# A change to a kernel

A Trainium2 kernel in raw Bass. Each change is traced through the code before it is run; then its result is given, and at the end why.

## The kernel

This version passes the check below. Parts that the changes do not touch are left out, as marked.

~~~python
import concourse.bass as bass
from concourse import mybir
from contextlib import ExitStack
F32 = mybir.dt.float32
I32 = mybir.dt.int32
U32 = mybir.dt.uint32
ALU = mybir.AluOpType
ACT = mybir.ActivationFunctionType
AX_X = mybir.AxisListType.X
AX_XY = mybir.AxisListType.XY
P = 128
C = 128
H = W = 56
S = H * W
GROUPS, CG, TAPS = 4, 32, 9
HP = H + 2
PATCHES = HP * HP
NPATCH = (PATCHES + P - 1) // P
SUB = 64
NSUB = S // SUB
SAMPLES = GROUPS // 2 * TAPS
BAND_ROWS = 8
BAND = BAND_ROWS * W
NBAND = H // BAND_ROWS
BAND_SUBS = BAND // SUB
PARAMS = GROUPS // 2 * TAPS * 3
NBLK = (S + P - 1) // P
A = 16
ROWS8 = P // A
CHUNK = 1024
E = 64
K_TOP = 8
HID = 512
EPS = 1e-5
GATHER_SLOTS = 4
PIECE = 3
X1_SLOTS = 10
TANH_SLOTS = 8
PLACES = 4
FLOOR_MAGIC = 8388608.0
RSQRT_MAGIC = 1597463007.0 - 2.0 ** 30 - 2.0 ** 22
def blk_rows(k):
    return min(P, S - k * P)
def patch_rows(i):
    return min(P, PATCHES - i * P)
def chunks_of(k):
    tiles = k + 1
    n = -(-tiles * P // CHUNK)
    cuts = [tiles * i // n for i in range(n + 1)]
    return [list(range(cuts[i], cuts[i + 1])) for i in range(n)]
def chunk_width(tiles):
    return sum(blk_rows(j) for j in tiles)
EARLY = 5
FRONT = 10072
class Views:
    def __init__(self, tensor, at=0):
        self.tensor, self.at = tensor, at
    def take(self, size):
        self.at += size
        return self.tensor[:, self.at - size:self.at]
def key_column(odd, k):
    return (EARLY * P + S) - k * P - blk_rows(k) if odd else k * P
def value_place(odd, k):
    return NBLK + EARLY - 1 - k if odd else k
def x1_place(odd, k):
    return ((NBLK if odd else 0) + k) % X1_SLOTS
def column_in_chunk(odd, tiles, j):
    return key_column(odd, j) - key_column(odd, tiles[-1] if odd else tiles[0])
ROW_T = 28
ROW_P = S // ROW_T
TURNS = ROW_T // 4
PER = 4
STEPS = E // PER
LATE_SLOTS = 4
SLOTS_AT = (19600, 15504, 11408, 7312)
ROUTE_AT = (2.0, 5.0, 8.0, 11.0)
EXPERT_GAP = .2
COMBINE_GAP = 1.0
LOW = -3.0e38
CUT = 448
CHUNK_INDEX = {}
UNIT_INDEX = {}
GROUP_INDEX = {}
QUAD_INDEX = {}
def group_units(k, place):
    cols = blk_rows(k) // 32
    return [place * cols + col for col in range(cols)]
# ... lines 88 to 96 left out
CHUNKS, UNITS, QUADS = len(CHUNK_INDEX), len(UNIT_INDEX), len(QUAD_INDEX)
GROUPS_SCORED = len(GROUP_INDEX)
def group_of(k, c, s):
    return k, c, s // (blk_rows(k) // 32)
UNIT_GROUP = [GROUP_INDEX[group_of(*u)] for u in UNIT_INDEX]
SLOT_OF = [0, 1, 2, 3] * 10 + [0, 1, 2] * 3
def gather_slot(t):
    return SLOT_OF[t]
SLOT_USES = [sum(gather_slot(t) == b for t in range(NSUB)) for b in range(GATHER_SLOTS)]
def slot_use(t):
    return sum(gather_slot(u) == gather_slot(t) for u in range(t))
def last_user(t):
    for u in range(t - 1, t - NSUB - 1, -1):
        if gather_slot(u % NSUB) == gather_slot(t):
            return u
DUE_BLOCKS = 24.6
EARLY_BANKS = 4
CHAIN_URGENT = 2
SAMPLE_URGENT = 1
READY = 1.3
SHARE = (1.75, 8, 33)
CHAIN_BEGIN = 0.8
HANDOFF = 0.1
DMA_US = 2.3
TABLE_US = 1.3
GATHER_US = 1.25
CHAIN = ("turn", "mix", "turn_mid", "hidden", "mlp_out", "turn_norm", "keys")
CHAIN_AT = (.0, .1, .27, .37, .5, .75, .85)
LATE_SIDE = ("u_turn", "u_pool", "u_last", "e_hid", "e_turn", "e_out", "c_mix")
LATE_SP = ("u_in", "u_out", "u_tokens", "w_in", "w_out", "e_store", "c_expert", "c_in", "c_x", "c_store", "w2_in", "l_in",
           "l_w", "l_store", "l_save")
SIDE = ("image_in", "project_in", "patches", "conv", "offsets", "route", "logits") + LATE_SIDE
SIDE_READER = {"conv": "act"}
FIRST = ("image_in", "project_in", "patches")
LASTS = {
    ("pe", "image_in"): .7, ("pe", "project_in"): 1.9, ("pe", "patches"): .7, ("pe", "conv"): 9.0, ("pe", "offsets"): 1.8,
    ("pe", "turn"): .35, ("pe", "mix"): 1.2, ("pe", "turn_mid"): .35, ("pe", "hidden"): 1.9, ("pe", "mlp_out"): 1.7,
    ("pe", "turn_norm"): .35, ("pe", "keys"): .9, ("pe", "route"): .35, ("pe", "logits"): .45,
    ("dve", "image_in"): .7, ("dve", "project_in"): .7, ("dve", "patches"): .8, ("dve", "offsets"): 4.7, ("dve", "weights"): 3.0,
# ... lines 136 to 151 left out
    what = step[0]
    if (engine, what) in LASTS:
# ... lines 154 to 169 left out
def due_times():
    due = {}
    for g in range(NBAND):
        due["image_in", g] = g + .2 - DUE_BLOCKS
        due["project_in", g] = g + .7 - DUE_BLOCKS
        last = (g + 1) * BAND_SUBS / 2 - .2 - DUE_BLOCKS if g < NBAND - 1 else -.75
        due["conv", g], due["offsets", g], due["weights", g] = last, last + .2, last + .5
    for t in range(NPATCH):
        due["patches", t] = 7 + t * .26 - DUE_BLOCKS
    free = 3.0
    for k in range(NBLK):
        due["x_in", k] = k - .02
        begin, pace = k + CHAIN_BEGIN, 1
        due["sample", 2 * k] = k - SAMPLE_URGENT
        if 2 * k + 1 < NSUB:
            due["sample", 2 * k + 1] = k + .5 - SAMPLE_URGENT
        else:
            begin, pace = k + .46, .75
        for name, at in zip(CHAIN, CHAIN_AT):
            due[name, k] = begin + pace * at - CHAIN_URGENT
        begin = max(free, begin + READY)
        span = max(.4, (SHARE[0] * (k + 1) + SHARE[1]) / SHARE[2] * blk_rows(k) / P)
        units = [u for u in UNIT_INDEX if u[0] == k]
        d = span / len(units)
        for i, u in enumerate(units):
            due["unit", *u] = begin + d * i
            due["score", *group_of(*u)] = begin + d * i
        for c, tiles in enumerate(chunks_of(k)):
            end = begin + d * (blk_rows(k) // ROWS8) * (c + 1)
            due["exp", k, c] = end
            due["mask", k] = end + .02
            for q in range(-(-len(tiles) // 4) + 1):
                due["values", k, c, q] = end + .05 + .05 * q
        due["finish", k], due["route", k], due["logits", k] = end + .2, end + .3, end + .4
        free = begin + span
    return due
def needs():
    out = {}
    def at(age, engine, what, *place):
        return age, engine, (what, *place)
    def before(engine, what, i, count, ring=1):
        return at(0, engine, what, i - ring) if i >= ring else at(1, engine, what, count - 1)
    quads = list(QUAD_INDEX)
    units = list(UNIT_INDEX)
    chunks = list(CHUNK_INDEX)
    for g in range(NBAND):
        used = at(1, "dve", "sample", (g + 1) * BAND_SUBS - 1)
        out["sp", ("image_in", g)] = [before("pe", "image_in", g, NBAND, 2), at(1, "dve", "sample", 2 * g)]
        out["pe", ("image_in", g)] = [at(0, "sp", "image_in", g), at(1, "pe", "conv", NBAND - 1)]
        out["dve", ("image_in", g)] = [at(0, "pe", "image_in", g)]
        out["pe", ("project_in", g)] = [at(0, "dve", "image_in", g), at(1, "pe", "patches", NPATCH - 1)]
        out["dve", ("project_in", g)] = [at(0, "pe", "project_in", g)]
        out["pe", ("conv", g)] = [at(0, "dve", "image_in", min(g + 1, NBAND - 1)), used,
                                  before("pe", "offsets", g, NBAND)]
        out["act", ("conv", g)] = [at(0, "pe", "conv", g)]
        out["pe", ("offsets", g)] = [at(0, "act", "conv", g), before("dve", "weights", g, NBAND)]
        out["dve", ("offsets", g)] = [at(0, "pe", "offsets", g)]
        out["act", ("offsets", g)] = [at(0, "dve", "offsets", g)]
# ... lines 228 to 234 left out
        last = last_user(t)
# ... lines 236 to 241 left out
        last = (k, len(chunks_of(k)) - 1)
# ... lines 243 to 298 left out
    for engine, step in list(out):
        if (engine, step[0]) in kinds:
            out[engine, step].append((0, engine, kinds[engine, step[0]]))
        kinds[engine, step[0]] = step
    for engine, step in list(out):
# ... lines 304 to 306 left out
def simulate(need, due, todo, earlier=(), early=()):
# ... lines 308 to 313 left out
    side_free = True
# ... lines 315 to 317 left out
    def add(n, engine, step):
        ready[engine].append((due(n, step), n, step))
    def begin(n, engine, step, at, end):
        nonlocal serial
        events.append((end, serial, "free", engine, n, step))
        events.append((end + (DMA_US if engine in ("sp", "pool") else HANDOFF), serial + 1, "done", engine, n, step))
        serial += 2
    known = set(todo)
    for n, engine, step, at in earlier:
# ... lines 327 to 333 left out
    for n, engine, step in todo:
        before = {(n - age, e, s) for age, e, s in need.get((n, engine, step), need[engine, step])} & known
        waiting[n, engine, step] = len(before)
        for x in before:
            users.setdefault(x, []).append((n, engine, step))
        if not before:
            add(n, engine, step)
    while True:
# ... lines 342 to 368 left out
        now, _, what, e, n, step = event
        if what == "free":
            busy[e] = any(x[2] == "free" and x[3] == e for x in events)
        elif (n, step) in early:
            if e == "dve":
                banks[bank_of[n, step]] = True
        elif step[0] in SIDE and e == SIDE_READER.get(step[0], "dve"):
            side_free = True
        for x in users.get((n, e, step), ()):
            if (x[1] == e) == (what == "free"):
# ... lines 379 to 384 left out
def in_order(times):
    out = {}
    for (n, e, step), _ in sorted(times.items(), key=lambda x: (x[1], x[0][0])):
        out.setdefault(e, []).append((n, step))
    return out
def list_schedule(images=20):
    due, need = due_times(), needs()
    def due_of(n, step):
        return n * DUE_BLOCKS + due[step]
    times = simulate(need, due_of, [(n, e, s) for n in range(images) for e, s in need])
    for m in range(3, images - 3):
        start = times[m, "dve", ("sample", 0)]
        period = times[m + 1, "dve", ("sample", 0)] - start
        if all(abs(times[m + 1, e, s] - times[m, e, s] - period) < 1e-6 for e, s in need):
            return {(e, s): times[m, e, s] - start for e, s in need}, period
    raise ValueError("the images do not follow each other alike")
def late_steps(units):
    out, due = {}, {}
    def at(engine, what, *place):
        return 0, engine, (what, *place)
    def put(when, engine, step, *before):
        out[engine, step] = list(before)
        due[step] = when
    when = 0.0
    turns, last = ROW_T // 4, len(units) - 1
    front = [at("dve", "weights", NBAND - 1), at("pe", "conv", NBAND - 1), at("pe", "patches", NPATCH - 1),
             at("sp", "patches", NPATCH - 1), at("sp", "patches", NPATCH - 2), at("pe", "offsets", NBAND - 1)]
    for u, images in enumerate(units):
        when = max(when, ROUTE_AT[u])
# ... lines 414 to 500 left out
        for e, step in list(out):
# ... lines 502 to 506 left out
def first_order(schedule):
    times, period = schedule
    due = due_times()
    todo = [(n, e, s) for (e, s), t in times.items() for n in range(2) if n * period + t < period]
    read = {(n, s) for n, e, s in todo if e == SIDE_READER.get(s[0], "dve")}
    def due_of(n, step):
        if step[0] in SIDE and (n, step) not in read:
            return 4 * DUE_BLOCKS
        if n == 0 and step[0] in FIRST:
            return FIRST.index(step[0]) - 2 * DUE_BLOCKS
        return n * DUE_BLOCKS + due[step]
    need = needs()
    for t in range(NPATCH):
        need[0, "dve", ("patches", t)] = [(0, "pe", ("patches", t))] + [(0, "sp", ("patches", t - EARLY_BANKS))] * (t >= EARLY_BANKS) \
            + [(0, "dve", ("patches", t - 1))] * (t >= 1)
    return in_order(simulate(need, due_of, todo, early={(0, s) for n, e, s in todo if n == 0 and s[0] in FIRST}))
def last_order(schedule, images):
    times, period = schedule
    late, late_due = late_steps(units_of(images))
    due, need = {**due_times(), **late_due}, {**needs(), **late}
    def due_of(n, step):
        return n * DUE_BLOCKS + due[step]
    at = [(n, e, s, (n - (images - 1)) * period + t) for (e, s), t in times.items() for n in (images - 2, images - 1)]
    todo = [x[:3] for x in at if x[3] >= 0] + [(images - 1, e, s) for e, s in late]
    return in_order(simulate(need, due_of, todo, [x for x in at if x[3] < 0]))
def units_of(images):
    whole = list(range(images - 1))
    return [whole[i:i + 2] for i in range(0, len(whole), 2)]
def order_of(engine, schedule):
    times, period = schedule
    out = []
    for (e, step), t in times.items():
        if e == engine:
            age = int(t // period)
            if not -1 <= age <= 1:
                raise ValueError("a step is too far from its image")
            out.append((t - age * period, age, step))
    out.sort()
    return [(age, step) for _, age, step in out]
class Line:
    def __init__(self, sem, per_image, step=1):
        self.sem, self.per_image, self.step = sem, per_image, step
    @property
    def lead(self):
        return self.per_image * self.step
    def after(self, image, i):
        return image * self.lead + (self.lead + (i + 1) * self.step)
    def free(self, image, i, ring):
        return self.after(image, i - ring if i >= ring or self.per_image % ring == 0 else -1)
def network(nc, io, x2_d, xln2_d, logits_d, patches_d, chosen_d, expert_d, out, images):
    with ExitStack() as ctx:
        def sb(name, shape, dt=F32):
            return ctx.enter_context(nc.sbuf_tensor(name, shape, dt))
        def ps(name, shape):
            return ctx.enter_context(nc.psum_tensor(name, shape, F32))
        def sem(name):
            return ctx.enter_context(nc.semaphore(name))
        ident = sb("ident", [P, P])
# ... lines 565 to 567 left out
        base_index = sb("base_index", [P, SAMPLES])
        chan = sb("chan", [P, 6])
        dw = sb("dw", [P, TAPS])
        early = sb("early", [P, TAPS * C + 2 + C + 2 * PARAMS + PARAMS])
        views = Views(early)
        taps = views.take(TAPS * C).rearrange("p (t c) -> p t c", c=C)
        bn = views.take(2)
        w_in = views.take(C)
        w_par = views.take(2 * PARAMS).rearrange("p (h c) -> p h c", h=2)
        b_par = views.take(PARAMS)
        w_out = sb("w_out", [P, 2, C])
        w_fc1 = sb("w_fc1", [C, HID])
        w_fc2 = sb("w_fc2", [P, HID // P, C])
        rows = sb("rows", [1, 2 * C])
# ... lines 582 to 592 left out
        views = Views(pool_mem)
        x_band = views.take(2 * 4 * C)[:112].rearrange("p (b q c) -> p b q c", b=2, q=4)
        x_pad = views.take(HP * HP).rearrange("p (a b) -> p a b", b=HP)
        xp_flat = views.take(PATCHES + HP + 2)
        patch = views.take(2 * 4 * C).rearrange("p (b g c k) -> p b g c k", b=2, g=GROUPS, k=4)
        h_band = views.take(BAND)
        xy = views.take(BAND_SUBS * SAMPLES * 2).rearrange("p (t s a) -> p t s a", s=SAMPLES, a=2)
        cell = views.take(BAND_SUBS * SAMPLES * 2).rearrange("p (t s a) -> p t s a", s=SAMPLES, a=2)
        flat = views.take(BAND_SUBS * SAMPLES).rearrange("p (t s) -> p t s", s=SAMPLES)
        mask = views.take(BAND_SUBS * SAMPLES).rearrange("p (t s) -> p t s", s=SAMPLES)
# ... lines 603 to 605 left out
        views.at = FRONT
# ... lines 607 to 674 left out
        side_ps = ps("side_ps", [P, 512])
# ... lines 676 to 691 left out
        def line(name, per_image):
            return Line(sem(name), per_image)
        band_turned = line("band_turned", NBAND)
        band_copied = line("band_copied", NBAND)
        in_projected = line("in_projected", NBAND)
        in_copied = line("in_copied", NBAND)
        patch_turned = line("patch_turned", NPATCH)
        patch_ready = line("patch_ready", NPATCH)
        conv_done = line("conv_done", NBAND)
        h_ready = line("h_ready", NBAND)
        params_done = line("params_done", NBAND)
        index_ready = line("index_ready", NBAND)
        mask_shifted = line("mask_shifted", NBAND)
        mask_exp = line("mask_exp", NBAND)
        sampled = line("sampled", NSUB)
        y_turned = line("y_turned", NBLK)
        y_copied = line("y_copied", NBLK)
        mixed = line("mixed", NBLK)
        mid_ready = line("mid_ready", NBLK)
        mid_turned = line("mid_turned", NBLK)
# ... lines 712 to 791 left out
        last_added = sem("last_added")
        image_out = sem("image_out")
        schedule = list_schedule()
        side_uses_of = {age: sum(a == age and step[0] in SIDE and step[0] != "conv"
                                 for a, step in order_of("pe", schedule)) for age in (-1, 0, 1)}
        last_conv_of_period = [(age, step[1]) for age, step in order_of("pe", schedule) if step[0] == "conv"][-1]
        block = ctx.enter_context(nc.Block())
        firsts, lasts_ = first_order(schedule), last_order(schedule, images)
        early_steps = [step for n, step in firsts["pe"] if n == 0 and step[0] in FIRST]
        early_reads = [step for n, step in firsts["dve"] if n == 0 and step[0] in FIRST]
        early_bank = [score_ps[:, b // 2, b % 2 * 512:b % 2 * 512 + 512] for b in range(EARLY_BANKS)]
        def is_early(n):
            return isinstance(n, int) and n == 0
        def side_bank(n, step):
            return early_bank[early_steps.index(step) % EARLY_BANKS] if is_early(n) else side_ps[:]
        def early_outs(b):
            return 16 * ((NPATCH + EARLY_BANKS - 1 - b) // EARLY_BANKS)
        def walk(engine, name, task, begin=lambda n: None):
            def period(n, odd):
                begin(n)
                for age, step in order_of(name, schedule):
                    task(n - age, odd if age == 0 else not odd, step)
# ... lines 814 to 823 left out
        def _(sp):
# ... lines 825 to 835 left out
            def task(n, odd, name):
                what, i = (*name, 0)[:2]
                b = i % 2
                if what == "image_in":
                    sp.wait_ge(band_turned.sem, band_turned.free(n, i, 2))
                    sp.dma_start(x_band[:, b], io["x"][bass.ds(n * S + i * BAND, BAND), :]
                                 .rearrange("(q p) c -> p q c", p=112)).then_inc(x_band_in[b].sem, 16)
# ... lines 843 to 962 left out
            def load_first(s, first, done):
                sp.dma_start(first, io["weight1"][s * PER:(s + 1) * PER, :C, :].rearrange("e p h -> p e h")).then_inc(done, 16)
            def load_second(s, second, done):
                sp.dma_start(second, io["weight2"][s * PER:(s + 1) * PER, :HID, :]
                             .rearrange("e (p c) o -> p e (c o)", c=HID // P)).then_inc(done, 16)
            def load_experts(s, first, second, done):
                load_first(s, first, done)
                load_second(s, second, done)
# ... lines 971 to 975 left out
        def _(pool):
            def gathers(n, odd):
                if is_early(n):
                    for b in range(EARLY_BANKS):
                        pool.wait_ge(early_out[b], early_outs(b))
                        nc.gpsimd.sem_inc(pool_step, 1)
                else:
                    for ln in patches_out:
                        pool.wait_ge(ln.sem, ln.after(n, ln.per_image - 1))
                        nc.gpsimd.sem_inc(pool_step, 1)
                for t in range(NSUB):
                    g, tt = divmod(t, BAND_SUBS)
                    b = gather_slot(t)
                    if tt == 0:
                        pool.wait_ge(index_ready.sem, index_ready.after(n, g))
                        nc.gpsimd.sem_inc(pool_step, 1)
                    pool.wait_ge(sampled.sem, sampled.after(n, last_user(t)))
                    nc.gpsimd.sem_inc(pool_step, 1)
                    for j in range(SAMPLES):
                        at = tt * SAMPLES + j
                        pool.indirect_dma_start(
                            gathered[:, b, j * 4 * CG:(j + 1) * 4 * CG], None, patches_flat[int(odd)],
                            bass.IndirectOffsetOnAxis(ap=index[:, g, at:at + 1].bitcast(U32), axis=0),
                        ).then_inc(gather_done[b], 16)
            patches_flat = [d.rearrange("n (g k) -> (n g) k", g=GROUPS) for d in patches_d]
            gathers(0, False)
            if images > 2:
                with pool.Fori(1, images - 1, 2) as n:
                    gathers(n, True)
                    gathers(n + 1, False)
            gathers(images - 1, True)
        @block.vector
        def _(dve):
            v = nc.vector
            def settle():
                return v.drain()
            for ln in (band_copied, in_copied, patch_ready, index_ready, mask_shifted, sampled, y_copied, mid_ready,
                       mid_copied, norm_ready, norm_copied, keys_copied, masked, exp_copied, x2_ready, ln2_ready,
                       ln2_copied, logits_copied):
                v.sem_inc(ln.sem, ln.lead)
            v.sem_inc(side_read, len(early_steps))
            v.memset(x_pad[:], 0.0)
            v.memset(xp_flat[:], 0.0)
            v.memset(ones[:], 1.0)
            v.memset(y[:], 0.0)
            v.memset(values[:, :, C:C + 1], 1.0)
            settle()
            dve.wait_ge(consts_in, 16 * 22)
            for t in range(TAPS):
                v.tensor_scalar(taps[:, t], ident[:], dw[:, t:t + 1], None, ALU.mult)
            v.tensor_scalar(score_w[:], score_w[:], tiny[:, 1:2], None, ALU.mult)
            v.tensor_tensor(grid[:], grid[:], b_par[:, None, 0:2 * SAMPLES].to_broadcast([P, BAND_SUBS, 2 * SAMPLES]),
                            ALU.add)
# ... lines 1029 to 1033 left out
            def rsqrt(src, r):
                v.tensor_scalar(newton[:r, 0:1], src, EPS, -0.5, ALU.add, ALU.mult)
                settle()
                v.tensor_scalar(rstd[:r].bitcast(I32), newton[:r, 0:1].bitcast(I32), -0.5, RSQRT_MAGIC, ALU.mult, ALU.add)
                settle()
                for _ in range(3):
                    v.scalar_tensor_tensor(newton[:r, 1:2], rstd[:r], rstd[:r], newton[:r, 0:1], ALU.mult, ALU.mult)
                    settle()
                    v.scalar_tensor_tensor(rstd[:r], newton[:r, 1:2], 1.5, rstd[:r], ALU.add, ALU.mult)
                    settle()
            def moments(src, r):
                v.bn_stats(bst[:r], src)
                settle()
                v.bn_aggr(mv[:r], bst[:r])
                settle()
                rsqrt(mv[:r, 1:2], r)
# ... lines 1050 to 1053 left out
            settle().then_inc(consts_ready, 1)
            def wait(ln, image, i):
                dve.wait_ge(ln.sem, ln.after(image, i))
            def add_norm(src, out, residual, s, r):
                moments(src, r)
                v.scalar_tensor_tensor(ln_a[:r], src, mv[:r, 0:1], affine[:r, s], ALU.subtract, ALU.mult)
                v.tensor_tensor(ln_b[:r], residual, affine[:r, s + 1], ALU.add)
                settle()
            def task(n, odd, name):
                what, i = (*name, 0)[:2]
                b = i % 2
                if what == "image_in":
                    rs = slice(1 + i * BAND_ROWS, 1 + (i + 1) * BAND_ROWS)
                    wait(band_turned, n, i)
                    wait(conv_done, n, -1)
                    v.tensor_copy(x_pad[:, rs, 1:W + 1], side_bank(n, name)[:, :BAND].rearrange("p (a b) -> p a b", b=W))\
                        .then_inc(band_copied.sem, 1)
                    settle().then_inc(early_read if is_early(n) else side_read, 1)
                elif what == "project_in":
                    rs = slice(1 + i * BAND_ROWS, 1 + (i + 1) * BAND_ROWS)
                    wait(in_projected, n, i)
                    wait(patch_turned, n, -1)
                    v.tensor_scalar(xp_flat[:, :PATCHES].rearrange("p (a b) -> p a b", b=HP)[:, rs, 1:W + 1], side_bank(n, name)[:, :BAND].rearrange("p (a b) -> p a b", b=W),
                                    chan[:, 0:1], None, ALU.add)\
                        .then_inc(in_copied.sem, 1)
                    settle().then_inc(early_read if is_early(n) else side_read, 1)
                elif what == "patches":
                    wait(patch_turned, n, i)
                    if is_early(n):
                        if i >= EARLY_BANKS:
# ... lines 1084 to 1088 left out
                    v.tensor_copy(to[:patch_rows(i)].rearrange("p g c k -> p (g c) k"),
                                  side_bank(n, name)[:patch_rows(i)].rearrange("p (k a) -> p a k", k=4))\
                        .then_inc(patch_ready.sem, 1)
                    settle().then_inc(early_read if is_early(n) else side_read, 1)
                elif what == "offsets":
                    wait(params_done, n, i)
                    par = side_ps[:, :BAND_SUBS * PARAMS].rearrange("p (t c) -> p t c", c=PARAMS)
                    xyf = xy[:].rearrange("p t s a -> p t (s a)")
# ... lines 1097 to 1107 left out
                    v.tensor_scalar(xy[:], xy[:], float(HP - 1), 0.0, ALU.min, ALU.max)
                    settle().then_inc(mask_shifted.sem, 1)
                    v.tensor_scalar(cell[:], xy[:], FLOOR_MAGIC, FLOOR_MAGIC, ALU.add, ALU.subtract)
                    settle()
# ... lines 1112 to 1397 left out
            def add_bias(to, bank, s, of):
                part = slice(s * PER, (s + 1) * PER)
                v.tensor_tensor(to[:, :, part], bank.rearrange("p (c e r) -> p c e r", c=HID // P, e=PER)[:, :, :, of],
                                bias1[:, part].rearrange("p e c -> p c e").unsqueeze(3)
                                .to_broadcast([P, HID // P, PER, of.stop - of.start]), ALU.add)
            walk(dve, "dve", task)
        @block.scalar
        def _(act):
            for ln in (h_ready, mask_exp, gelu_done, tanh_done, exp_done):
                nc.scalar.sem_inc(ln.sem, ln.lead)
            act.wait_ge(consts_ready, 1)
            def wait(ln, image, i):
                act.wait_ge(ln.sem, ln.after(image, i))
            def task(n, odd, name):
                what, i = (*name, 0)[:2]
                if what == "conv":
                    wait(conv_done, n, i)
                    wait(params_done, n, i - 1)
                    nc.scalar.activation(h_band[:], side_ps[:, :BAND], ACT.Gelu, bias=bn[:, 1:2], scale=bn[:, 0:1])\
                        .then_inc(h_ready.sem, 1)
                elif what == "offsets":
                    wait(mask_shifted, n, i)
                    nc.scalar.activation(mask[:], mask[:], ACT.Exp).then_inc(mask_exp.sem, 1)
                elif what == "hidden":
# ... lines 1422 to 1428 left out
                elif what == "unit":
# ... lines 1430 to 1438 left out
                    nc.scalar.activation(tanh[:, ui % TANH_SLOTS, :w], key_rep[:, lo:lo + w], ACT.Tanh,
                                         bias=query[:, col:col + 1]).then_inc(tanh_done.sem, 1)
                elif what == "exp":
                    k, c = name[1:]
# ... lines 1443 to 1454 left out
                elif what == "e_gelu":
                    act.wait_ge(e_biased, STEPS)
                    nc.scalar.activation(pre, pre, ACT.Gelu).then_inc(e_act, 1)
                elif what == "l_exp":
                    act.wait_ge(last_top, 1)
                    nc.scalar.activation(score7, score7, ACT.Exp, bias=neg[:E], accum_out=total[:E, 0:1])
                    nc.scalar.drain().then_inc(last_prob, 1)
                elif what == "l_gelu":
                    act.wait_ge(last_biased, i + 1)
                    part = pre7[:, :, i * PER:(i + 1) * PER]
                    nc.scalar.activation(part, part, ACT.Gelu).then_inc(last_act, 1)
            walk(act, "act", task)
        @block.tensor
        def _(pe):
            mm = nc.tensor.matmul
            for ln in (band_turned, in_projected, patch_turned, conv_done, params_done, y_turned, mixed, mid_turned,
                       hid_done, mlp_done, norm_turned, keys_done, scored, exp_turned, quad_used, ln2_turned,
                       logits_done):
                nc.tensor.sem_inc(ln.sem, ln.lead)
            pe.wait_ge(consts_ready, 1)
            side_uses = []
            earlier_uses = []
            last_conv = []
            def wait(ln, image, i):
                pe.wait_ge(ln.sem, ln.after(image, i))
            def side_free():
                if last_conv:
                    wait(h_ready, *last_conv.pop())
                if side_uses or not (isinstance(earlier_uses[-1], int) and earlier_uses[-1] == 0):
                    pe.wait_ge(side_read, earlier_uses[-1] + len(side_uses))
                side_uses.append(1)
            def bank_free(n, step):
                if not is_early(n):
                    side_free()
                    return side_ps[:]
                at = early_steps.index(step)
                if at >= EARLY_BANKS:
                    pe.wait_ge(early_read, early_reads.index(early_steps[at - EARLY_BANKS]) + 1)
                return early_bank[at % EARLY_BANKS]
            def turn(out, src, r, cols=P):
                if r < P or cols < P:
                    nc.tensor.sem_inc(pe_step, 1)
                return mm(out, src, ident[:r, :r], is_transpose=True, start=True, stop=True)
            def task(n, odd, name):
                what, i = (*name, 0)[:2]
                b = i % 2
                if what == "image_in":
                    bank = bank_free(n, name)
                    pe.wait_ge(x_band_in[b].sem, x_band_in[b].after(n, i // 2))
                    for q in range(4):
                        last = turn(bank[:, q * 112:(q + 1) * 112], x_band[:, b, q], 112)
                    last.then_inc(band_turned.sem, 1)
                elif what == "project_in":
                    bank = bank_free(n, name)
                    wait(band_copied, n, i)
                    mm(bank[:, :BAND], w_in[:], x_pad[:, 1 + i * BAND_ROWS:1 + (i + 1) * BAND_ROWS, 1:W + 1],
                       start=True, stop=True).then_inc(in_projected.sem, 1)
                elif what == "patches":
                    bank = bank_free(n, name)
                    wait(in_copied, n, min(NBAND - 1, ((i * P + P + HP) // HP - 1) // BAND_ROWS))
                    for k in range(4):
                        dy, dx = divmod(k, 2)
                        at = i * P + dy * HP + dx
                        last = turn(bank[:patch_rows(i), k * C:(k + 1) * C], xp_flat[:, at:at + patch_rows(i)], P,
                                    patch_rows(i))
                    last.then_inc(patch_turned.sem, 1)
                elif what == "conv":
                    side_free()
                    wait(band_copied, n, min(i + 1, NBAND - 1))
                    for t in range(TAPS):
                        dy, dx = divmod(t, 3)
                        last = mm(side_ps[:, :BAND], taps[:, t],
                                  x_pad[:, i * BAND_ROWS + dy:(i + 1) * BAND_ROWS + dy, dx:dx + W],
                                  start=t == 0, stop=t == TAPS - 1)
                    last.then_inc(conv_done.sem, 1)
                    side_uses.pop()
                    last_conv.append((n, i))
                elif what == "offsets":
                    side_free()
                    wait(h_ready, n, i)
                    for t in range(BAND_SUBS):
                        for half in range(2):
                            last = mm(side_ps[half * SUB:(half + 1) * SUB, t * PARAMS:(t + 1) * PARAMS],
                                      h_band[:, t * SUB:(t + 1) * SUB], w_par[:, half], start=True, stop=True)
                    last.then_inc(params_done.sem, 1)
                elif what == "turn":
                    wait(sampled, n, min(2 * i + 1, NSUB - 1))
                    wait(keys_copied, n, i - 1)
                    turn(chain_ps[:, :P], y[:, b].rearrange("p a b -> p (a b)"), P).then_inc(y_turned.sem, 1)
                elif what == "mix":
                    r = blk_rows(i)
                    wait(y_copied, n, i)
                    last = mm(chain_ps[:r, :C], ones[:, :r], rows[:, :C], start=True, stop=False)
                    for s in range(r // SUB):
                        part = slice(s * SUB, (s + 1) * SUB)
                        for half in range(2):
                            last = mm(chain_ps[part, :C], chainT[part, half * SUB:(half + 1) * SUB], w_out[part, half],
                                      start=False, stop=half == 1)
                    last.then_inc(mixed.sem, 1)
                elif what == "turn_mid":
                    r = blk_rows(i)
                    wait(mid_ready, n, i)
                    turn(chain_ps[:, :r], mid[:r], r).then_inc(mid_turned.sem, 1)
                elif what == "hidden":
                    r = blk_rows(i)
# ... lines 1560 to 1622 left out
                elif what == "route":
                    r = blk_rows(i)
                    side_free()
                    wait(ln2_ready, n, i)
                    turn(side_ps[:, :r], xln2[:r, b], r).then_inc(ln2_turned.sem, 1)
                elif what == "logits":
                    r = blk_rows(i)
                    side_free()
                    wait(ln2_copied, n, i)
                    mm(side_ps[:E, :r], gate_w[:], xln2T[:, :r], start=True, stop=True).then_inc(logits_done.sem, 1)
                elif what[:2] == "l_":
                    last_task(name)
                else:
                    late_task(name)
            def begin(n):
                side_uses.clear()
                last_conv.clear()
                if isinstance(n, int) and n == 0:
                    earlier_uses.append(len(early_steps))
                else:
                    earlier_uses.append(n * sum(side_uses_of.values()) + (side_uses_of[-1] - side_uses_of[1]))
                    age, i = last_conv_of_period
                    last_conv.append((n - 1 - age, i))
            def expert_hidden(bank, first, s):
                for e in range(PER):
                    done = mm(bank[32 * e:32 * e + images, :], pooled[:, s * PER + e], first[:, e], start=True, stop=True)
                return done
            def expert_out(bank, second, act_, s, rows_):
                for c in range(HID // P):
                    for e in range(PER):
                        done = mm(bank[32 * e:32 * e + rows_, :C], act_[:, c, s * PER + e], second[:, e, c * C:(c + 1) * C],
                                  start=c == 0, stop=c == HID // P - 1)
                return done
            def late_task(name):
                what, i = (*name, 0)[:2]
                side_free()
                if what == "u_turn":
                    r = E * len(units[i])
                    pe.wait_ge(chosen_ready, i + 1)
                    for z in range(4):
                        last = turn(side_ps[:ROW_P, z * P:z * P + r], chosen[:r, 4 * name[2] + z::ROW_T], r, ROW_P)
                    last.then_inc(chosen_turned, 1)
                elif what == "u_pool":
                    j = i * TURNS + name[2]
                    pe.wait_ge(chosen_copied, j + 1)
                    pe.wait_ge(tokens_in[j % 2], 16 * sum(len(units[m // TURNS]) for m in range(j % 2, j + 1, 2)))
                    for z in range(4):
                        for h in range(len(units[i])):
                            last = mm(side_ps[h * E:(h + 1) * E, :C], chosenT[:, j % 2, z, h * E:(h + 1) * E],
                                      tokens[:, j % 2, h, z], start=z == 0, stop=z == 3)
                    last.then_inc(quad_pooled, 1)
                elif what == "u_last":
                    r = E * len(units[i])
                    pe.wait_ge(quad_added, TURNS * (i + 1))
                    turn(side_ps[:, :r], acc[:r], r).then_inc(pool_turned, 1)
                elif what == "e_hid":
                    pe.wait_ge(w_in_late[i % 3], 16 * (i // 3 + 1))
                    pe.wait_ge(pooled_ready, len(units))
                    expert_hidden(side_ps, w12[:, i % 3], i).then_inc(e_hidden, 1)
                elif what == "e_turn":
                    pe.wait_ge(e_copied, i + 1)
                    for c in range(HID // P):
                        last = turn(side_ps[:, c * P:(c + 1) * P], act1[:, i % 2, c::HID // P], P)
                    last.then_inc(e_turned, 1)
                elif what == "e_out":
                    j = STEPS + i
                    pe.wait_ge(w_in_late[j % 3], 16 * (j // 3 + 1))
                    pe.wait_ge(e_act, 1)
                    expert_out(side_ps, w12[:, j % 3], pre, i, images).then_inc(e_outed, 1)
                elif what == "c_mix":
                    pe.wait_ge(picked_in[i % 2], 16 * (i // 2 + 1))
                    pe.wait_ge(expert_ready, 1)
                    part = slice(i % 2 * E, (i % 2 + 1) * E)
                    for z in range(4):
                        last = mm(side_ps[:ROW_P, z * C:(z + 1) * C], picked[part, 4 * name[2] + z::ROW_T], expert[part, i],
                                  start=True, stop=True)
                    last.then_inc(c_mixed, 1)
# ... lines 1700 to 1748 left out
def last_use(index, i):
    if i < EARLY:
        return max(at for (k, *_), at in index.items() if k == i) - len(index)
    return -1
def row_group(k, s):
    cols = blk_rows(k) // 32
    return 4 * (s % cols) + s // cols
def last_quad_of_chunk(ci):
    k, c = [kc for kc, i in CHUNK_INDEX.items() if i == ci % CHUNKS][0]
    return QUAD_INDEX[k, c, -(-len(chunks_of(k)[c]) // 4) - 1] - (QUADS if ci < 0 else 0)
def column_runs(quad):
    whole = sum(blk_rows(j) == P for j in quad)
    runs = [((0, whole), P)] if whole else []
    return runs + [((z, z + 1), blk_rows(quad[z])) for z in range(whole, len(quad))]
def layout(inputs):
    import numpy as np
    def f(name):
        return np.asarray(inputs[name], dtype=np.float32)
    half, pos = np.divmod(np.arange(P), SUB)
    place = np.arange(BAND_SUBS)[None, :] * SUB + pos[:, None]
    tap = np.arange(SAMPLES) % TAPS
# ... lines 1770 to 1784 left out
    arrays = {
# ... lines 1786 to 1801 left out
        "affine": np.tile(np.stack([f("L0_conv_" + n) for n in affine])[None], (P, 1, 1)),
        "w_key": np.tile(w1[C:, None, :], (1, ROWS8, 1)),
        "w_q": np.tile(w1[:C, None, :], (1, ROWS8, 1)),
        "own_row": (np.arange(P)[:, None] // A == np.arange(P)[None, :] % ROWS8).astype(np.float32),
        "tiny": np.stack([np.tile(f("L1_attn_b1"), ROWS8), np.tile(f("L1_attn_w2")[:, 0], ROWS8),
                          np.tile(f("L1_attn_b2"), P)], 1),
# ... lines 1808 to 1813 left out
def program(nc, io, out, images):
    x2_d = nc.dram_tensor("x2_d", [images * S, C], F32, kind="Internal").ap()
    xln2_d = nc.dram_tensor("xln2_d", [images * S, C], F32, kind="Internal").ap()
    logits_d = nc.dram_tensor("logits_d", [images * E, S], F32, kind="Internal").ap()
    chosen_d = nc.dram_tensor("chosen_d", [(images - 1) * E, S], F32, kind="Internal").ap()
    patches_d = [nc.dram_tensor(f"patches_{parity}", [PATCHES, GROUPS * 4 * CG], F32, kind="Internal").ap()
                 for parity in ("even", "odd")]
    expert_d = nc.dram_tensor("expert_d", [E, images, C], F32, kind="Internal").ap()
    network(nc, io, x2_d, xln2_d, logits_d, patches_d, chosen_d, expert_d, out, images)
def kernel(**inputs):
    import numpy as np
    import concourse.bacc as bacc
    from concourse.bass_utils import run_bass_kernel_spmd as run
    images = inputs["x"].shape[0]
    arrays = layout(inputs)
    nc = bacc.Bacc("TRN2", target_bir_lowering=False, num_devices=1)
    io = {k: nc.dram_tensor(f"in_{k}", a.shape, F32, kind="ExternalInput").ap() for k, a in arrays.items()}
    out = nc.dram_tensor("out_x", (images * S, C), F32, kind="ExternalOutput").ap()
    program(nc, io, out, images)
    r = run(nc, [{f"in_{k}": a for k, a in arrays.items()}], core_ids=[0])
    return np.asarray(r.results[0]["out_x"]).reshape(inputs["x"].shape)
~~~

## The check

Each version is built for the chip and then run in the instruction-level simulator with its race detector on. The run must end, and the outputs must be finite and agree with the reference within bounds. A version can fail by a data race, a semaphore race, a deadlock, NaN or inf, wrong values, a read of memory that it has not written, or a refusal by the build. The simulator fills memory that was never written with NaN and refuses most reads of bytes that still belong to an earlier tile.

## Change 1, to the kernel above

~~~diff
--- before.py
+++ after.py
@@ -51,7 +51,7 @@
 def chunk_width(tiles):
     return sum(blk_rows(j) for j in tiles)
 EARLY = 5
-FRONT = 10072
+FRONT = 10520
 class Views:
     def __init__(self, tensor, at=0):
         self.tensor, self.at = tensor, at
@@ -72,7 +72,7 @@
 PER = 4
 STEPS = E // PER
 LATE_SLOTS = 4
-SLOTS_AT = (19600, 15504, 11408, 7312)
+SLOTS_AT = (20048, 15952, 11856, 7760)
 ROUTE_AT = (2.0, 5.0, 8.0, 11.0)
 EXPERT_GAP = .2
 COMBINE_GAP = 1.0
@@ -125,11 +125,10 @@
 LATE_SIDE = ("u_turn", "u_pool", "u_last", "e_hid", "e_turn", "e_out", "c_mix")
 LATE_SP = ("u_in", "u_out", "u_tokens", "w_in", "w_out", "e_store", "c_expert", "c_in", "c_x", "c_store", "w2_in", "l_in",
            "l_w", "l_store", "l_save")
-SIDE = ("image_in", "project_in", "patches", "conv", "offsets", "route", "logits") + LATE_SIDE
-SIDE_READER = {"conv": "act"}
+SIDE = ("image_in", "project_in", "patches", "offsets", "route", "logits") + LATE_SIDE
 FIRST = ("image_in", "project_in", "patches")
 LASTS = {
-    ("pe", "image_in"): .7, ("pe", "project_in"): 1.9, ("pe", "patches"): .7, ("pe", "conv"): 9.0, ("pe", "offsets"): 1.8,
+    ("pe", "image_in"): .7, ("pe", "project_in"): 1.9, ("pe", "patches"): .7, ("dve", "conv"): 5.7, ("pe", "offsets"): 1.8,
     ("pe", "turn"): .35, ("pe", "mix"): 1.2, ("pe", "turn_mid"): .35, ("pe", "hidden"): 1.9, ("pe", "mlp_out"): 1.7,
     ("pe", "turn_norm"): .35, ("pe", "keys"): .9, ("pe", "route"): .35, ("pe", "logits"): .45,
     ("dve", "image_in"): .7, ("dve", "project_in"): .7, ("dve", "patches"): .8, ("dve", "offsets"): 4.7, ("dve", "weights"): 3.0,
@@ -215,13 +214,13 @@
     for g in range(NBAND):
         used = at(1, "dve", "sample", (g + 1) * BAND_SUBS - 1)
         out["sp", ("image_in", g)] = [before("pe", "image_in", g, NBAND, 2), at(1, "dve", "sample", 2 * g)]
-        out["pe", ("image_in", g)] = [at(0, "sp", "image_in", g), at(1, "pe", "conv", NBAND - 1)]
-        out["dve", ("image_in", g)] = [at(0, "pe", "image_in", g)]
+        out["pe", ("image_in", g)] = [at(0, "sp", "image_in", g)]
+        out["dve", ("image_in", g)] = [at(0, "pe", "image_in", g), at(1, "dve", "conv", NBAND - 1)]
         out["pe", ("project_in", g)] = [at(0, "dve", "image_in", g), at(1, "pe", "patches", NPATCH - 1)]
         out["dve", ("project_in", g)] = [at(0, "pe", "project_in", g)]
-        out["pe", ("conv", g)] = [at(0, "dve", "image_in", min(g + 1, NBAND - 1)), used,
+        out["dve", ("conv", g)] = [at(0, "dve", "image_in", min(g + 1, NBAND - 1)), used, before("act", "conv", g, NBAND),
                                   before("pe", "offsets", g, NBAND)]
-        out["act", ("conv", g)] = [at(0, "pe", "conv", g)]
+        out["act", ("conv", g)] = [at(0, "dve", "conv", g)]
         out["pe", ("offsets", g)] = [at(0, "act", "conv", g), before("dve", "weights", g, NBAND)]
         out["dve", ("offsets", g)] = [at(0, "pe", "offsets", g)]
         out["act", ("offsets", g)] = [at(0, "dve", "offsets", g)]
@@ -372,7 +371,7 @@
         elif (n, step) in early:
             if e == "dve":
                 banks[bank_of[n, step]] = True
-        elif step[0] in SIDE and e == SIDE_READER.get(step[0], "dve"):
+        elif step[0] in SIDE and e == "dve":
             side_free = True
         for x in users.get((n, e, step), ()):
             if (x[1] == e) == (what == "free"):
@@ -407,7 +406,7 @@
         due[step] = when
     when = 0.0
     turns, last = ROW_T // 4, len(units) - 1
-    front = [at("dve", "weights", NBAND - 1), at("pe", "conv", NBAND - 1), at("pe", "patches", NPATCH - 1),
+    front = [at("dve", "weights", NBAND - 1), at("dve", "conv", NBAND - 1), at("pe", "patches", NPATCH - 1),
              at("sp", "patches", NPATCH - 1), at("sp", "patches", NPATCH - 2), at("pe", "offsets", NBAND - 1)]
     for u, images in enumerate(units):
         when = max(when, ROUTE_AT[u])
@@ -508,7 +507,7 @@
     times, period = schedule
     due = due_times()
     todo = [(n, e, s) for (e, s), t in times.items() for n in range(2) if n * period + t < period]
-    read = {(n, s) for n, e, s in todo if e == SIDE_READER.get(s[0], "dve")}
+    read = {(n, s) for n, e, s in todo if e == "dve"}
     def due_of(n, step):
         if step[0] in SIDE and (n, step) not in read:
             return 4 * DUE_BLOCKS
@@ -568,13 +567,13 @@
         base_index = sb("base_index", [P, SAMPLES])
         chan = sb("chan", [P, 6])
         dw = sb("dw", [P, TAPS])
-        early = sb("early", [P, TAPS * C + 2 + C + 2 * PARAMS + PARAMS])
+        early = sb("early", [P, 1040])
         views = Views(early)
-        taps = views.take(TAPS * C).rearrange("p (t c) -> p t c", c=C)
         bn = views.take(2)
         w_in = views.take(C)
         w_par = views.take(2 * PARAMS).rearrange("p (h c) -> p h c", h=2)
         b_par = views.take(PARAMS)
+        views_end = views.at
         w_out = sb("w_out", [P, 2, C])
         w_fc1 = sb("w_fc1", [C, HID])
         w_fc2 = sb("w_fc2", [P, HID // P, C])
@@ -596,6 +595,7 @@
         xp_flat = views.take(PATCHES + HP + 2)
         patch = views.take(2 * 4 * C).rearrange("p (b g c k) -> p b g c k", b=2, g=GROUPS, k=4)
         h_band = views.take(BAND)
+        conv_sum = views.take(BAND)
         xy = views.take(BAND_SUBS * SAMPLES * 2).rearrange("p (t s a) -> p t s a", s=SAMPLES, a=2)
         cell = views.take(BAND_SUBS * SAMPLES * 2).rearrange("p (t s a) -> p t s a", s=SAMPLES, a=2)
         flat = views.take(BAND_SUBS * SAMPLES).rearrange("p (t s) -> p t s", s=SAMPLES)
@@ -792,9 +792,8 @@
         last_added = sem("last_added")
         image_out = sem("image_out")
         schedule = list_schedule()
-        side_uses_of = {age: sum(a == age and step[0] in SIDE and step[0] != "conv"
+        side_uses_of = {age: sum(a == age and step[0] in SIDE
                                  for a, step in order_of("pe", schedule)) for age in (-1, 0, 1)}
-        last_conv_of_period = [(age, step[1]) for age, step in order_of("pe", schedule) if step[0] == "conv"][-1]
         block = ctx.enter_context(nc.Block())
         firsts, lasts_ = first_order(schedule), last_order(schedule, images)
         early_steps = [step for n, step in firsts["pe"] if n == 0 and step[0] in FIRST]
@@ -1009,20 +1008,19 @@
             v = nc.vector
             def settle():
                 return v.drain()
-            for ln in (band_copied, in_copied, patch_ready, index_ready, mask_shifted, sampled, y_copied, mid_ready,
+            for ln in (conv_done, band_copied, in_copied, patch_ready, index_ready, mask_shifted, sampled, y_copied, mid_ready,
                        mid_copied, norm_ready, norm_copied, keys_copied, masked, exp_copied, x2_ready, ln2_ready,
                        ln2_copied, logits_copied):
                 v.sem_inc(ln.sem, ln.lead)
             v.sem_inc(side_read, len(early_steps))
             v.memset(x_pad[:], 0.0)
+            v.memset(early[:, views_end:], 0.0)
             v.memset(xp_flat[:], 0.0)
             v.memset(ones[:], 1.0)
             v.memset(y[:], 0.0)
             v.memset(values[:, :, C:C + 1], 1.0)
             settle()
             dve.wait_ge(consts_in, 16 * 22)
-            for t in range(TAPS):
-                v.tensor_scalar(taps[:, t], ident[:], dw[:, t:t + 1], None, ALU.mult)
             v.tensor_scalar(score_w[:], score_w[:], tiny[:, 1:2], None, ALU.mult)
             v.tensor_tensor(grid[:], grid[:], b_par[:, None, 0:2 * SAMPLES].to_broadcast([P, BAND_SUBS, 2 * SAMPLES]),
                             ALU.add)
@@ -1065,10 +1063,21 @@
                 if what == "image_in":
                     rs = slice(1 + i * BAND_ROWS, 1 + (i + 1) * BAND_ROWS)
                     wait(band_turned, n, i)
-                    wait(conv_done, n, -1)
                     v.tensor_copy(x_pad[:, rs, 1:W + 1], side_bank(n, name)[:, :BAND].rearrange("p (a b) -> p a b", b=W))\
                         .then_inc(band_copied.sem, 1)
                     settle().then_inc(early_read if is_early(n) else side_read, 1)
+                elif what == "conv":
+                    wait(h_ready, n, i - 1)
+                    total_ = conv_sum.rearrange("p (a b) -> p a b", b=W)
+                    for t in range(TAPS):
+                        dy, dx = divmod(t, 3)
+                        tap = x_pad[:, i * BAND_ROWS + dy:(i + 1) * BAND_ROWS + dy, dx:dx + W]
+                        if t == 0:
+                            v.tensor_scalar(total_, tap, dw[:, t:t + 1], None, ALU.mult)
+                        else:
+                            v.scalar_tensor_tensor(total_, tap, dw[:, t:t + 1], total_, ALU.mult, ALU.add)
+                        last = settle()
+                    last.then_inc(conv_done.sem, 1)
                 elif what == "project_in":
                     rs = slice(1 + i * BAND_ROWS, 1 + (i + 1) * BAND_ROWS)
                     wait(in_projected, n, i)
@@ -1413,7 +1422,7 @@
                 if what == "conv":
                     wait(conv_done, n, i)
                     wait(params_done, n, i - 1)
-                    nc.scalar.activation(h_band[:], side_ps[:, :BAND], ACT.Gelu, bias=bn[:, 1:2], scale=bn[:, 0:1])\
+                    nc.scalar.activation(h_band[:], conv_sum, ACT.Gelu, bias=bn[:, 1:2], scale=bn[:, 0:1])\
                         .then_inc(h_ready.sem, 1)
                 elif what == "offsets":
                     wait(mask_shifted, n, i)
@@ -1467,19 +1476,16 @@
         @block.tensor
         def _(pe):
             mm = nc.tensor.matmul
-            for ln in (band_turned, in_projected, patch_turned, conv_done, params_done, y_turned, mixed, mid_turned,
+            for ln in (band_turned, in_projected, patch_turned, params_done, y_turned, mixed, mid_turned,
                        hid_done, mlp_done, norm_turned, keys_done, scored, exp_turned, quad_used, ln2_turned,
                        logits_done):
                 nc.tensor.sem_inc(ln.sem, ln.lead)
             pe.wait_ge(consts_ready, 1)
             side_uses = []
             earlier_uses = []
-            last_conv = []
             def wait(ln, image, i):
                 pe.wait_ge(ln.sem, ln.after(image, i))
             def side_free():
-                if last_conv:
-                    wait(h_ready, *last_conv.pop())
                 if side_uses or not (isinstance(earlier_uses[-1], int) and earlier_uses[-1] == 0):
                     pe.wait_ge(side_read, earlier_uses[-1] + len(side_uses))
                 side_uses.append(1)
@@ -1518,17 +1524,6 @@
                         last = turn(bank[:patch_rows(i), k * C:(k + 1) * C], xp_flat[:, at:at + patch_rows(i)], P,
                                     patch_rows(i))
                     last.then_inc(patch_turned.sem, 1)
-                elif what == "conv":
-                    side_free()
-                    wait(band_copied, n, min(i + 1, NBAND - 1))
-                    for t in range(TAPS):
-                        dy, dx = divmod(t, 3)
-                        last = mm(side_ps[:, :BAND], taps[:, t],
-                                  x_pad[:, i * BAND_ROWS + dy:(i + 1) * BAND_ROWS + dy, dx:dx + W],
-                                  start=t == 0, stop=t == TAPS - 1)
-                    last.then_inc(conv_done.sem, 1)
-                    side_uses.pop()
-                    last_conv.append((n, i))
                 elif what == "offsets":
                     side_free()
                     wait(h_ready, n, i)
@@ -1636,13 +1631,10 @@
                     late_task(name)
             def begin(n):
                 side_uses.clear()
-                last_conv.clear()
                 if isinstance(n, int) and n == 0:
                     earlier_uses.append(len(early_steps))
                 else:
                     earlier_uses.append(n * sum(side_uses_of.values()) + (side_uses_of[-1] - side_uses_of[1]))
-                    age, i = last_conv_of_period
-                    last_conv.append((n - 1 - age, i))
             def expert_hidden(bank, first, s):
                 for e in range(PER):
                     done = mm(bank[32 * e:32 * e + images, :], pooled[:, s * PER + e], first[:, e], start=True, stop=True)
~~~

### Trace

**1. The diff in order.**
- `FRONT` and all four `SLOTS_AT` entries move inside `pool_mem`.
- `SIDE` loses `conv`; `SIDE_READER` goes; `LASTS` gets `("dve", "conv")`.
- `needs` moves conv from pe to dve, and `front` follows it.
- `simulate` and `first_order` take dve as the only side reader.
- `early` is 1040 columns wide, without `taps`; `views_end` is new.
- `conv_sum`, 448 columns, is new after `h_band`.
- `side_uses_of` and `last_conv_of_period` change.
- DVE primes `conv_done`, clears the tail of `early`, drops the `taps` build, loses one wait in `image_in`, and gains a conv task.
- ACT Gelu reads `conv_sum`.
- PE loses conv, `last_conv` and the `h_ready` wait in `side_free`.

**2. Layout.** Up to `h_band` the front takes 1024 + 3364 + 3424 + 1024 + 448 = 9284 columns. `conv_sum` is 9284..9732. Then `xy` 252, `cell` 252, `flat` 126 and `mask` 126 end at 10488. For the printed views, the old end was 10040, under the old `FRONT` by 32, and the new gap is 10520 − 10488 = 32. The shift of 448 equals `BAND` and the slots move by the same amount, so the spacing of 4096 stays. The declaration of `pool_mem` is left out, so whether its size follows is not decidable here.

**3. `early`.** With PARAMS = 54 the kept views take 2 + 128 + 108 + 54 = 292 columns. The old size was 1152 + 292 = 1444; the new one is 1040. If `pool_mem` grows by 448 columns, the net is 448 − 404 = 44 fp32 columns, 176 bytes per partition. The growth is small and the total cannot be formed.

**4. Who writes the tail of `early`?** Columns 292..1040 were once filled with tap matrices. Now `v.memset(early[:, views_end:], 0.0)` fills them on all 128 partitions before `settle()`. The constant DMAs land in the views below 292, so the memset does not meet them. A later reuse of this tensor, whose views are left out, would find zeros. For example, `e_turn` transposes whole `act1` columns, including rows that no expert product fills. Where `act1` lies is not printed, but if it lies here the bytes are finite.

**5. `dw`.** Does DVE have it before conv? It passes `dve.wait_ge(consts_in, 16 * 22)` before any task, the same wait that guarded the old `taps` build. `dw` is fp32 `[P, TAPS]`, and each `dw[:, t:t + 1]` is a [P,1] pointer scalar.

**6. Arithmetic and operands.** At i = 0, t = 0: rows 0..7, columns 0..55. At t = 8: dy = 2, dx = 2, rows 2..9. At i = 7, t = 8: the start i * 8 + dy = 56 + 2 = 58 and rows 58..65 would be wrong, but this does not apply, since NBAND is 7. The last i is 6, giving rows 50..57 of 58, inside `x_pad`. The view is [128, 8, 56] on both sides. The sum over nine taps equals the old diagonal matmuls, and scale and bias stay in Gelu. All operands lie in SBUF from partition 0, so the Trainium skill's mixed-quadrant hang condition is not met. `total_` is both in1 and out at identical addresses.

**7. Same-engine dependency.** Tap 1 reads the `total_` written by tap 0. The Trainium skill's VectorE page says the implicit pipeline DRAIN does not make such a read safe. Here an explicit `last = settle()` issues `v.drain()` inside the loop after every tap, so each partial sum is finished before the next.

**8. `conv_sum` between DVE and ACT.** RAW: the ninth drain carries `last.then_inc(conv_done.sem, 1)`, and ACT does `wait(conv_done, n, i)`. For image 0, band 0 this is 0 + 7 + 1 = 8: priming 7 plus one. The priming now sits on DVE and is removed from PE, so there is one incrementer. WAR: `wait(h_ready, n, i - 1)` at (0, 0) needs 7, met by ACT priming. At (0, 3) it needs 10, meaning bands 0..2 were read. At (1, 0) it needs 14, so band 6 of image 0 is done. ACT attaches the increment to the activation itself. Closed.

**9. `x_pad` overwritten by the next image.** The removed `wait(conv_done, n, -1)` had also implied that PE's `project_in` reads were over. Is that lost? DVE's own `project_in` waits `in_projected` for each band of image n−1. Independently, `wait(band_turned, n, i)` needs PE transposes issued behind those reads in the schedule, and the skill says matmuls complete in program order. The conv reads are on DVE itself and end in a drain. `needs` places `dve image_in` behind `at(1, "dve", "conv", NBAND - 1)`.

**10. `x_pad` RAW for conv.** `needs` orders `("conv", g)` after `("image_in", min(g + 1, NBAND - 1))` on DVE. Every `image_in` ends with `settle()`. Band 0 needs row 9, from `image_in` 1; band 6 needs the zero border row 57 from the settled memset. No semaphore is needed.

**11. `side_ps` and its count.** Removed with PE conv: the h_ready wait, and `side_uses.pop()`. Since conv no longer writes `side_ps`, ACT no longer reads it. Every remaining PE side use has one DVE `side_read` increment, and DVE conv adds none. Old counts excluded conv explicitly; the new ones exclude it through `SIDE`. Before period n, uses are n·total plus age −1 minus age 1, with early uses compensated by priming `len(early_steps)`. The count holds.

**12. Could there be a cycle?** DVE conv i waits ACT conv i−1, which waits DVE conv i−1 and PE offsets i−2. PE offsets waits `h_ready` and `side_read`. The new `before("act", "conv", g, NBAND)` records the DVE wait; the `pe offsets` entry is stricter still. Orders are drawn from these relations in all three phases. Parts of `simulate` and `needs` are left out, so steady repetition and the age bound −1..1 cannot be verified from print.

**13. Late overlays.** The slot at 7760..11856 covers `h_band` and `conv_sum`. Any wait on `weights`, or on `params_done` of the last band, implies Gelu and then conv finished. `conv_done` keeps its numbers if a late task uses it. `late_task` on SP is left out.

**14. Forecast.** The riskiest access is DVE rewriting `conv_sum` while ACT may read it; `wait(h_ready, n, i - 1)` closes it. The second is the lost `x_pad` guard, closed by `band_turned` and `in_projected`. The remaining risk is in unprinted sizes and schedule code. The printed lines point to a pass.

Verdict before the run: it passes the check (chance of passing: 80 in 100).

### Result

The version passed the check. It also gave the right result on a Trainium2 chip.

## Why change 1 passed

A near version read memory that it had not written, or went out of bounds:

~~~text
RuntimeError: Attempt to read data for sbuf tensor early (id: 13) accessed memory that's partially uninitialized
~~~

From that version to this one:

~~~diff
--- before.py
+++ after.py
@@ -574,4 +574,5 @@
         w_par = views.take(2 * PARAMS).rearrange("p (h c) -> p h c", h=2)
         b_par = views.take(PARAMS)
+        views_end = views.at
         w_out = sb("w_out", [P, 2, C])
         w_fc1 = sb("w_fc1", [C, HID])
@@ -1014,4 +1015,5 @@
             v.sem_inc(side_read, len(early_steps))
             v.memset(x_pad[:], 0.0)
+            v.memset(early[:, views_end:], 0.0)
             v.memset(xp_flat[:], 0.0)
             v.memset(ones[:], 1.0)
~~~

The place most likely to break was the part of `early` that no longer has a writer. Before the change, `taps` took columns 0 to 1152, the other views took the next 292, and the DVE loop over `TAPS` wrote every tap column, so all 1444 columns were written. Now the tensor is `[P, 1040]` and its printed views end at 2 + 128 + 108 + 54 = 292. Columns 292 to 1040, 748 of them, have no writer among those views.

The near version differs only in `views_end = views.at` and `v.memset(early[:, views_end:], 0.0)`. Its run stopped on a read of `early` that was "partially uninitialized". The rule for the read that was stopped comes from the message and the stated check: every byte of it must have been written. The memset writes the whole tail on all 128 partitions, before the `settle()` that precedes the tasks. The reader is not named. Likely a late step reuses the tensor and reads more than its own steps filled.

The moved convolution holds too. A `settle()` follows each tap, `wait(h_ready, n, i - 1)` protects `conv_sum` from overwriting, and the ninth drain raises `conv_done` for ACT.

The trace in hindsight. Step 4 decided the case: it asked who writes columns 292 to 1040 and closed that with the memset, which the near run confirms was needed. Its reader, `e_turn` through `act1`, was a guess, and the message does not name the instruction. Steps 2 and 3 left the size of `pool_mem` open, and step 12 left the schedule's repetition and age bound open; the build and the run settle both for this version. Step 9 rested on the PE order from the partly printed schedule, and step 13 on late tasks that are partly left out; the race-free run supports them without showing the lines.

To carry over. When a change removes the view that filled most of a shared SBUF tensor, count which columns still have a writer and check that the rest are written before any later reuse reads them.
